# A change to a kernel

A Trainium2 kernel in raw Bass. Each change is traced through the code before it is run; then its result is given, and at the end why.

## The kernel

This version passes the check below. Parts that the changes do not touch are left out, as marked.

~~~python
from contextlib import ExitStack
import concourse.bass as bass
from concourse import mybir
F32 = mybir.dt.float32
BF16 = mybir.dt.bfloat16
I32 = mybir.dt.int32
U32 = mybir.dt.uint32
ALU = mybir.AluOpType
ACT = mybir.ActivationFunctionType
AX_X = mybir.AxisListType.X
P = 128
QUAD = 4
NQ = P // QUAD
SLOTS = 8
UN = 4
GNN_EPS = 1e-7
LN_EPS = 1e-5
C_RSTD, C_NMR, C_W1, C_W2, C_TOKEN, C_POS1, C_POS2, C_SPARE = range(P, P + 8)
W_A = P + 8
C_Z, C_Y = P + 8, P + 8 + P
W_B = C_Y + P
NOWHERE = 1 << 20
def build(nc, x, adj, eW, Wx, Wh, b, gate_w, gate_b, w1, b1, w2, b2, gamma, beta, out):
    NE, _, F = w1.shape
    NBLK = P + NE
    NQUAD = NBLK // QUAD
    RING = 6
    NIT = NBLK + 8
    NIN = NBLK + 4
    PAIRS = NE // 2
    REGION = P * P + 2 * P
    TAIL = PAIRS * REGION
    SHIFT = 4096
    ROWS = TAIL + NE * P
    with ExitStack() as ctx:
        def sb(name, shape, dt=F32):
            return ctx.enter_context(nc.sbuf_tensor(name, shape, dt))
        front = ExitStack()
        def fsb(name, shape, dt=F32):
            return front.enter_context(nc.sbuf_tensor(name, shape, dt))
        def sem(name):
            return ctx.enter_context(nc.semaphore(name))
        bank = [ctx.enter_context(nc.psum_tensor(f"bank{i}", [P, 512], F32)) for i in range(8)]
# ... lines 44 to 98 left out
        AX = fsb("AX", [P, P, P])
        HT = fsb("HT", [P, 2, QUAD * P])
# ... lines 101 to 104 left out
        den = fsb("den", [P, QUAD])
        hot = fsb("hot", [P, 2, (QUAD + 1) * 2 * NE], BF16)
        picked = fsb("picked", [P, QUAD * 2, NE])
        x1T = fsb("x1T", [P, 2, QUAD * P])
        bnb = fsb("bnb", [P, SLOTS, QUAD, 6])
        mv = fsb("mv", [P, SLOTS, QUAD, 2])
        nrm = fsb("nrm", [P, SLOTS, QUAD])
        sc = fsb("sc", [P, 5, 2 * QUAD])
        scq = fsb("scq", [P, SLOTS, QUAD])
        bnb2 = fsb("bnb2", [P, 2, QUAD, 6])
        ve2 = fsb("ve2", [P, 2, QUAD])
        lgs = fsb("lgs", [P, 2, QUAD, NE])
        mvs = fsb("mvs", [P, 2, QUAD, 2])
        mx8 = fsb("mx8", [P, 2, QUAD, 8])
        ix8 = fsb("ix8", [P, 2, QUAD, 8], U32)
        s_ld = [sem(f"s_ld{i}") for i in range(SLOTS)]
        s_x2 = [sem(f"s_x2{i}") for i in range(UN)]
        s_w = sem("s_w")
        s_const = sem("s_const")
        s_scq = sem("s_scq")
        s_prep = sem("s_prep")
        s_prepe = sem("s_prepe")
        s_bn = sem("s_bn")
        s_st = sem("s_st")
        s_pc = sem("s_pc")
        s_xs = sem("s_xs")
        s_m1 = sem("s_m1")
        s_ae = sem("s_ae")
        s_rn = sem("s_rn")
        s_th = sem("s_th")
        s_ht = sem("s_ht")
        s_x1 = sem("s_x1")
        s_b2 = sem("s_b2")
        s_v2 = sem("s_v2")
        s_pr = sem("s_pr")
        s_r2 = sem("s_r2")
        s_keep = sem("s_keep")
        s_xt = sem("s_xt")
        s_xe = sem("s_xe")
        s_lg = sem("s_lg")
        s_l1 = sem("s_l1")
        s_l2 = sem("s_l2")
        s_mx = sem("s_mx")
        s_ix = sem("s_ix")
        s_kt = sem("s_kt")
        s_fill = sem("s_fill")
        s_fv = sem("s_fv")
        s_sct = [sem(f"s_sct{i}") for i in range(SLOTS)]
        s_dd, s_ex, s_w1, s_hot, s_nm, s_cnt, s_pos, s_sel, s_red, s_d, s_den, s_chain = (
            sem("s_" + k) for k in ("dd", "ex", "w1", "hot", "nm", "cnt", "pos", "sel", "red", "d", "den", "chain"))
        padded, starts, tables = sem("padded"), sem("starts"), sem("tables")
        padded_b, coded, s_row = sem("padded_b"), sem("coded"), sem("s_row")
        r_w, r_c, r_pool, r_b2, w2_ok = (sem(k) for k in ("r_w", "r_c", "r_pool", "r_b2", "w2_ok"))
        dram_a = nc.dram_tensor("rows_by_first", [ROWS, W_A], F32)
        dram_b = nc.dram_tensor("rows_by_second", [ROWS, W_B], F32)
        x_bt = x.rearrange("b l d -> l b d")
        a_bt = adj.rearrange("b l m -> l b m")
        block = front.enter_context(nc.Block())
        def hold(eng, semaphore, value):
            value = value if isinstance(value, int) else eng.to_reg(value)
            eng.wait_ge(s_const, 1)
            eng.wait_ge(semaphore, value)
        regs = {}
        def numbers(eng, table, most=NE - 1):
            n = regs[id(eng)] = regs.get(id(eng), 0) + 1
            four = [eng.alloc_register(f"expert{n}_{j}") for j in range(QUAD)]
            eng.reg_load(four, table)
            return [bass.RuntimeValue.of_register_unchecked(k).with_bounds(min_val=0, max_val=most) for k in four]
        def pad(eng, e0):
            for e in (e0, e0 + 4):
                for row in numbers(eng, padi[0:1, e:e + 4], ROWS - P):
                    eng.dma_start(dram_a.ap()[bass.ds(row, P), :], filler[:, 0:W_A]).then_inc(padded, 16)
        def pad_b(eng):
            for e in range(0, NE, 4):
                for row in numbers(eng, padi[0:1, NE + e:NE + e + 4], ROWS - P):
                    eng.dma_start(dram_b.ap()[bass.ds(row, P), :], filler[:, :]).then_inc(padded_b, 16)
        limit = {}
        def scatter(dst, idx, src, n):
            return nc.gpsimd.indirect_dma_start(dst, bass.IndirectOffsetOnAxis(ap=idx, axis=0), src, None,
                                                bounds_check=limit[n], oob_is_err=False)
        def beyond(q, n):
            return not (isinstance(q, int) and q < n)
        def quads(eng, body, n=UN):
            for u in range(n):
                body(u, u)
            with eng.Fori(1, NQ // n) as J:
                for u in range(n):
                    body(n * J + u, u)
        @block.sync
        def _(sp):
            for dst, src in ((eW_sb[:, :], eW), (Wx_sb[:, :], Wx), (Wh_sb[:, :], Wh),
                             (gw_sb[:, :], gate_w), (bcol[:, :], b.rearrange("(u o) -> u o", o=1)),
                             (gb_bc[:, :], gate_b.rearrange("(o e) -> o e", o=1).broadcast_to([P, NE]))):
                sp.dma_start(dst, src).then_inc(s_w, 16)
            def batches(q, u):
                if beyond(q, SLOTS):
                    sp.wait_ge(s_m1, q - SLOTS + 1)
                sp.dma_start(xq[:, u, :].rearrange("p (b d) -> p b d", b=QUAD),
                             x_bt[:, bass.ds(QUAD * q, QUAD), :]).then_inc(s_ld[u], 16)
                sp.dma_start(aq[:, u, :].rearrange("p (b d) -> p b d", b=QUAD),
                             a_bt[:, bass.ds(QUAD * q, QUAD), :]).then_inc(s_ld[u], 16)
            def tiles(q, u):
                if beyond(q, UN):
                    sp.wait_ge(s_x1, q - UN + 1)
                sp.dma_start(x2r[:, u, :].rearrange("p (i d) -> p i d", i=QUAD),
                             x[:, bass.ds(QUAD * q, QUAD), :]).then_inc(s_x2[u], 16)
            def filled(dst, w, n):
                return sp.dma_start(dst.rearrange("(i p) w -> p i w", p=P),
                                    filler[:, 0:w].rearrange("p (o w) -> p o w", o=1).broadcast_to([P, n, w]))
            quads(sp, batches, SLOTS)
            for u in range(UN):
                tiles(u, u)
            for k in range(3):
                sp.dma_start(b2k[k * NE:(k + 1) * NE, :], b2).then_inc(r_b2, 16)
            sp.dma_start(W2[:, :, :, :], w2.rearrange("e (c f) h -> f e c h", c=2)).then_inc(r_b2, 16)
            sp.wait_ge(s_fv, 1)
            filled(dram_a.ap()[TAIL:ROWS, :], W_A, NE).then_inc(s_fill, 16)
            for u in range(UN):
                tiles(UN + u, u)
            filled(dram_b.ap()[TAIL:ROWS, :], W_B, NE).then_inc(s_fill, 16)
            sp.dma_start(W1b[:, :, 0:F], w1.rearrange("e h f -> h e f")).then_inc(r_w, 16)
            for c in range(2):
                sp.dma_start(W1b[:, :, F + c], b1.rearrange("e (c f) -> c f e", c=2)[c],
                             allow_slow_non_contiguous=True).then_inc(r_w, 16)
            for dst, src in ((gm_bc, gamma), (bt_bc, beta)):
                sp.dma_start(dst[:, :], src.rearrange("(o e) -> o e", o=1).broadcast_to([P, P])).then_inc(r_w, 16)
            with sp.Fori(2, NQ // UN) as J:
                for u in range(UN):
                    tiles(UN * J + u, u)
            sp.wait_ge(starts, 1)
            pad(sp, 0)
        @block.gpsimd
        def _(pool):
            g = nc.gpsimd
            g.memset(ident[:, :], 0.0).then_inc(s_pc, 1)
            g.memset(mhalf[:, :], -0.5)
            g.memset(eps_ln[:, :], LN_EPS)
            pool.wait_ge(s_pc, 1)
            g.affine_select(out=ident[:, :], in_=ident[:, :], compare_op=ALU.not_equal, fill=1.0, base=0,
                            pattern=[[-1, P]], channel_multiplier=1).then_inc(s_pc, 1)
            pool.wait_ge(s_pc, 2)
            g.tensor_scalar(center[:, :], ident[:, :], -1.0 / P, None, ALU.add).then_inc(s_const, 1)
            g.memset(filler[:, :], 0.0).then_inc(s_pc, 1)
            pool.wait_ge(s_pc, 3)
            g.iota(filler[:, C_TOKEN:C_TOKEN + 1].bitcast(I32), [[0, 1]], base=NOWHERE, channel_multiplier=1)
            g.iota(filler[:, C_POS2:C_POS2 + 1].bitcast(I32), [[0, 1]], base=NOWHERE,
                   channel_multiplier=1).then_inc(s_fv, 1)
            g.memset(st[:, :, :, C_SPARE], 0.0).then_inc(s_row, 1)
            def scale(q, u):
                if u % 2 == 0:
                    return
                n = 3 * ((q + 1) // 2)
                pool.wait_ge(s_st, q + 1)
                g.tensor_tensor(sc[:, 1, :], mv[:, u - 1:u + 1, :, 1].rearrange("p u j -> p (u j)"), eps_ln[:, :], ALU.add)
                g.tensor_scalar(sc[:, 0, :], nrm[:, u - 1:u + 1, :].rearrange("p u j -> p (u j)"), GNN_EPS, None,
                                ALU.max).then_inc(s_pc, 1)
                pool.wait_ge(s_pc, n + 1)
                g.tensor_tensor(sc[:, 2, :], sc[:, 0, :], sc[:, 1, :], ALU.mult).then_inc(s_pc, 1)
                pool.wait_ge(s_pc, n + 2)
                g.tensor_tensor(sc[:, 3, :], sc[:, 0, :], sc[:, 2, :], ALU.mult).then_inc(s_pc, 1)
                pool.wait_ge(s_pc, n + 3)
                if beyond(q, SLOTS):
                    pool.wait_ge(s_xs, q - SLOTS + 1)
                g.tensor_tensor(scq[:, u - 1:u + 1, :].rearrange("p u j -> p (u j)"), sc[:, 3, :], mhalf[:, :],
                                ALU.pow).then_inc(s_scq, 2)
            def rstd(q, u):
                h = u % 2
                pool.wait_ge(s_v2, q + 1)
                g.tensor_tensor(st[:, u, :, C_RSTD], ve2[:, h, :], mhalf[:, 0:QUAD], ALU.pow).then_inc(s_r2, 1)
            def send(q, u):
                hold(pool, s_d, q + 1)
                for j in range(QUAD):
                    scatter(dram_a.ap(), st[:, u, j, C_POS1:C_POS1 + 1].bitcast(I32), st[:, u, j, :],
                            ROWS).then_inc(s_sct[u], 16)
            quads(pool, scale, SLOTS)
            pool.wait_ge(s_row, 1)
            for n in (P * P, ROWS):
                limit[n] = pool.to_reg(n - 1)
            g.memset(ones[:, :], 1.0).then_inc(r_pool, 1)
            g.memset(tri[:, :], 1.0).then_inc(r_pool, 1)
            g.memset(posr[:, :, :, :], 0.0).then_inc(r_pool, 1)
            pool.wait_ge(r_pool, 3)
            g.affine_select(out=tri[:, :], in_=tri[:, :], compare_op=ALU.is_gt, fill=0.0, base=0,
                            pattern=[[1, P]], channel_multiplier=-1)
            g.iota(iota_e[:, :], [[0, 2 * QUAD], [1, NE]], base=0, channel_multiplier=0,
                   allow_small_or_imprecise_dtypes=True)
            ends = posr[:, 1, QUAD, :].rearrange("p (r k o) -> p r k o", r=2, o=2)
            g.iota(ends[:, :, :, 0], [[0, 2], [REGION, PAIRS]], base=0, channel_multiplier=0,
                   allow_small_or_imprecise_dtypes=True)
            g.iota(ends[:, :, :, 1], [[0, 2], [-REGION, PAIRS]], base=1 - REGION, channel_multiplier=0,
                   allow_small_or_imprecise_dtypes=True).then_inc(r_pool, 1)
            g.iota(tok[:, :], [[1, P]], base=0, channel_multiplier=P).then_inc(r_pool, 1)
            pool.wait_ge(r_pool, 5)
            g.tensor_copy(base[:, :], posr[:, 1, QUAD, :]).then_inc(r_c, 1)
            def rest():
                g.iota(iota_b[:, :], [[P, 2]], base=0, channel_multiplier=1,
                       allow_small_or_imprecise_dtypes=True)
                g.memset(et_pe[:, :, :], 0)
                g.memset(et_act[:, :, :], 0)
                g.memset(sel[:, :, :], 0.0).then_inc(r_pool, 1)
                pool.wait_ge(r_pool, 6)
                for k in range(3):
                    g.affine_select(out=sel[:, :, :], in_=sel[:, :, :], compare_op=ALU.not_equal, fill=1.0,
                                    base=-NE * k, pattern=[[-1, NE], [0, P]],
                                    channel_multiplier=1).then_inc(r_pool, 1)
                    pool.wait_ge(r_pool, 7 + k)
            rest()
            def turn(q, u):
                if beyond(q, 1):
                    rstd(q - 1, (u - 1) % SLOTS)
                if beyond(q, 3):
                    send(q - 3, (u - 3) % SLOTS)
            quads(pool, turn, SLOTS)
            rstd(NQ - 1, SLOTS - 1)
            for k in range(3):
                send(NQ - 3 + k, SLOTS - 3 + k)
        @block.tensor
        def _(pe):
            mm = nc.tensor.matmul
            pe.wait_ge(s_w, 16 * 6)
            pe.wait_ge(s_const, 1)
# ... lines 326 to 330 left out
            def agg(q, u):
                pe.wait_ge(s_xs, q + 1)
                if beyond(q, 2):
                    pe.wait_ge(s_ae, q - 1)
                for j in range(QUAD):
                    i = mm(ps_agg[u % 2][:, j * P:(j + 1) * P], xs[:, u % 2, j * P:(j + 1) * P],
                           aq[:, u, j * P:(j + 1) * P], start=True, stop=True)
                i.then_inc(s_m1, 1)
            def turn_h(q, u):
                if beyond(q, 1):
                    pe.wait_ge(s_x1, q)
                for j in range(QUAD):
                    i = nc.tensor.transpose(ps_ht[:, j * P:(j + 1) * P], HT[:, u % 2, j * P:(j + 1) * P], ident[:, :])
                i.then_inc(s_ht, 1)
            def turn_x(q, u):
                pe.wait_ge(s_x1, q + 1)
                if beyond(q, 1):
                    pe.wait_ge(s_xe, q)
                for j in range(QUAD):
                    i = nc.tensor.transpose(ps_xt[:, j * P:(j + 1) * P], st[:, u % SLOTS, j, 0:P],
                                            ident[:, :])
                i.then_inc(s_xt, 1)
            def logits(q, u):
                pe.wait_ge(s_xe, q + 1)
                if beyond(q, 1):
                    pe.wait_ge(s_l1, q)
                for j in range(QUAD):
                    i = mm(ps_lg[:, j * NE:(j + 1) * NE], x1T[:, u % 2, j * P:(j + 1) * P], gwc[:, :],
                           start=True, stop=True)
                i.then_inc(s_lg, 1)
            def count(q, u):
                pe.wait_ge(s_hot, q + 1)
                if beyond(q, 2):
                    pe.wait_ge(s_pos, q - 1)
                o, w = ps_agg[u % 2], 2 * NE
                m = hot[:, u % 2, w:]
                mm(o[:, 0:5 * w], ones[:, :], hot[:, u % 2, :], start=True, stop=False, skip_group_check=True)
                mm(o[:, 0:4 * w], tri[:, :], m, start=False, stop=False, skip_group_check=True)
                for k in range(3, 0, -1):
                    i = mm(o[:, (5 - k) * w:5 * w], ones[:, :], m[:, 0:k * w], start=False, stop=k == 1,
                           skip_group_check=True)
                i.then_inc(s_cnt, 1)
            def fresh(q, u):
                return mm(ps_rnn[u % 2][:, :], Ec[:, :], AX[:, bass.ds(QUAD * q, QUAD), :], start=True, stop=True,
                          skip_group_check=True)
            def steps(q, u):
                for k in range(QUAD):
                    if k or beyond(q, 1):
                        pe.wait_ge(s_th, QUAD * q + k)
                        h = (u if k else u - 1) % 2
                        mm(ps_rnn[u % 2][:, k * P:(k + 1) * P], Wh_sb[:, :],
                           HT[:, h, ((k - 1) % QUAD) * P:((k - 1) % QUAD + 1) * P], start=False, stop=True,
                           skip_group_check=True).then_inc(s_rn, 1)
                    if k == 0 and not (isinstance(q, int) and q == NQ - 1):
                        fresh(q + 1, u + 1)
                    if k == 1 and beyond(q, 1):
                        turn_h(q - 1, u - 1)
                    if k == 2 and beyond(q, 3):
                        count(q - 3, u - 3)
                    if k == 2 and beyond(q, 2):
                        logits(q - 2, u - 2)
                    if k == 3 and beyond(q, 1):
                        turn_x(q - 1, u - 1)
            quads(pe, agg, SLOTS)
            pe.wait_ge(s_ae, NQ)
            fresh(0, 0).then_inc(s_rn, 1)
            for u in range(SLOTS):
                steps(u, u)
            with pe.Fori(1, NQ // SLOTS - 1) as J:
                for u in range(SLOTS):
                    steps(SLOTS * J + u, u)
            for u in range(SLOTS):
                steps(NQ - SLOTS + u, u)
            pe.wait_ge(s_th, P)
            turn_h(NQ - 1, UN - 1)
            count(NQ - 3, UN - 3)
            logits(NQ - 2, UN - 2)
            turn_x(NQ - 1, SLOTS - 1)
            logits(NQ - 1, UN - 1)
            count(NQ - 2, UN - 2)
            count(NQ - 1, UN - 1)
            pe.wait_ge(coded, 1)
            for r in range(2):
# ... lines 414 to 418 left out
        def _(act):
            a = nc.scalar.activation
            act.wait_ge(s_prep, 1)
            nc.scalar.copy(eWcT[:, :], bank[7][:, 0:P]).then_inc(s_prepe, 1)
            act.wait_ge(s_prep, 2)
            nc.scalar.copy(Ec[:, :], bank[7][:, P:2 * P])
            nc.scalar.copy(gwc[:, :], bank[7][:, 2 * P:2 * P + NE]).then_inc(s_prepe, 1)
            def scaled(q, u):
                act.wait_ge(s_scq, q + 1)
                act.wait_ge(s_ld[u], 32 * (q - u) // SLOTS + 32)
                if beyond(q, 2):
                    act.wait_ge(s_m1, q - 1)
                for j in range(QUAD):
                    i = a(xs[:, u % 2, j * P:(j + 1) * P], xq[:, u, j * P:(j + 1) * P], ACT.Identity,
                          scale=scq[:, u, j:j + 1])
                i.then_inc(s_xs, 1)
            def agg_out(q, u):
                act.wait_ge(s_m1, q + 1)
                nc.scalar.copy(AX[:, :, bass.ds(QUAD * q, QUAD)],
                               ps_agg[u % 2][:, :].rearrange("p (b t) -> p t b", b=QUAD)).then_inc(s_ae, 1)
            def first(q, u):
                scaled(q, u)
                if beyond(q, 1):
                    agg_out(q - 1, u - 1)
            def x1T_out(q, u):
                act.wait_ge(s_xt, q + 1)
                if beyond(q, 2):
                    act.wait_ge(s_lg, q - 1)
                nc.scalar.copy(x1T[:, u % 2, :], ps_xt[:, :]).then_inc(s_xe, 1)
            def exps(q, u):
                act.wait_ge(s_dd, q + 1)
                if beyond(q, 2):
                    act.wait_ge(s_w1, q - 1)
                a(ex[:, u % 2, :], dd[:, u % 2, :], ACT.Exp).then_inc(s_ex, 1)
            def steps(q, u):
                for k in range(QUAD):
                    if k == 0 and beyond(q, 2):
                        act.wait_ge(s_ht, q - 1)
                    act.wait_ge(s_rn, QUAD * q + k + 1)
                    a(HT[:, u % 2, k * P:(k + 1) * P], ps_rnn[u % 2][:, k * P:(k + 1) * P], ACT.Tanh,
                      bias=bcol[:, :]).then_inc(s_th, 1)
                    if k == 0 and beyond(q, 2):
                        x1T_out(q - 2, u - 2)
                    if k == 1 and beyond(q, 3):
                        exps(q - 3, u - 3)
            quads(act, first, SLOTS)
            agg_out(NQ - 1, UN - 1)
            quads(act, steps)
            exps(NQ - 3, UN - 3)
            x1T_out(NQ - 2, UN - 2)
            x1T_out(NQ - 1, UN - 1)
            exps(NQ - 2, UN - 2)
            exps(NQ - 1, UN - 1)
            act.wait_ge(starts, 1)
            pad(act, 8)
        @block.vector
        def _(dve):
            v = nc.vector
            def stats(q, u):
                dve.wait_ge(s_ld[u], 32 * (q - u) // SLOTS + 32)
                if beyond(q, SLOTS):
                    dve.wait_ge(s_scq, q - u % 2 - SLOTS + 2)
                for j in range(QUAD):
                    i = v.bn_stats(bnb[:, u, j, :], xq[:, u, j * P:(j + 1) * P])
                i.then_inc(s_bn, 1)
                dve.wait_ge(s_bn, q + 1)
                v.tensor_reduce(nrm[:, u, :], aq[:, u, :].rearrange("p (b d) -> p b d", b=QUAD), AX_X, ALU.add)
                for j in range(QUAD):
                    i = v.bn_aggr(mv[:, u, j, :], bnb[:, u, j, :])
                i.then_inc(s_st, 1)
            def tile_a(q, u):
                dve.wait_ge(s_ht, q + 1)
                dve.wait_ge(s_x2[u % UN], 16 * (q - u % UN) // UN + 16)
                if beyond(q, SLOTS):
                    dve.wait_ge(s_sct[u], 64 * (q - u) // SLOTS)
                v.tensor_tensor(st[:, u, :, 0:P], ps_ht[:, :].rearrange("p (i d) -> p i d", i=QUAD),
                                x2r[:, u % UN, :].rearrange("p (i d) -> p i d", i=QUAD), ALU.add).then_inc(s_x1, 1)
            def tile_b(q, u):
                dve.wait_ge(s_x1, q + 1)
                for j in range(QUAD):
                    i = v.bn_stats(bnb2[:, u % 2, j, :], st[:, u, j, 0:P])
                i.then_inc(s_b2, 1)
            def tile_b2(q, u):
                if beyond(q, 2):
                    hold(dve, s_nm, q - 1)
                hold(dve, s_b2, q + 1)
                for j in range(QUAD):
                    i = v.bn_aggr(mvs[:, u % 2, j, :], bnb2[:, u % 2, j, :])
                i.then_inc(s_pr, 1)
            def tile_b3(q, u):
                dve.wait_ge(s_pr, q + 1)
                if beyond(q, 2):
                    dve.wait_ge(s_r2, q - 1)
                v.tensor_scalar(ve2[:, u % 2, :], mvs[:, u % 2, :, 1], LN_EPS, None, ALU.add).then_inc(s_v2, 1)
            def gate_1(q, u):
                h = u % 2
                dve.wait_ge(s_lg, q + 1)
                dve.wait_ge(s_r2, q + 1)
                v.tensor_tensor(lgs[:, h, :, :], ps_lg[:, 0:QUAD * NE].rearrange("p (i e) -> p i e", i=QUAD),
                                st[:, u, :, C_RSTD:C_RSTD + 1].broadcast_to([P, QUAD, NE]), ALU.mult).then_inc(s_l1, 1)
                v.scalar_tensor_tensor(out=st[:, u, :, C_NMR], in0=mvs[:, h, :, 0], scalar=-1.0,
                                       in1=st[:, u, :, C_RSTD], op0=ALU.mult, op1=ALU.mult).then_inc(s_nm, 1)
            def gate_2(q, u):
                h = u % 2
                dve.wait_ge(s_l1, q + 1)
                v.tensor_tensor(lgs[:, h, :, :], lgs[:, h, :, :],
                                gb_bc[:, :].rearrange("p (o e) -> p o e", o=1).broadcast_to([P, QUAD, NE]),
                                ALU.add).then_inc(s_l2, 1)
            def gate_3(q, u):
                h = u % 2
                if beyond(q, 2):
                    hold(dve, s_hot, q - 1)
                hold(dve, s_l2, q + 1)
                for j in range(QUAD):
                    i = v.max(mx8[:, h, j, :], lgs[:, h, j, :])
                i.then_inc(s_mx, 1)
            def gate_4(q, u):
                h = u % 2
                hold(dve, s_mx, q + 1)
                for j in range(QUAD):
                    i = v.max_index(ix8[:, h, j, :], mx8[:, h, j, :], lgs[:, h, j, :])
                i.then_inc(s_ix, 1)
                if beyond(q, 2):
                    dve.wait_ge(s_ex, q - 1)
                v.tensor_tensor(dd[:, h, :], mx8[:, h, :, 1], mx8[:, h, :, 0], ALU.subtract).then_inc(s_dd, 1)
            def gate_5(q, u):
                h = u % 2
                dve.wait_ge(s_ix, q + 1)
                if beyond(q, 2):
                    dve.wait_ge(s_cnt, q - 1)
                v.tensor_tensor(hot[:, h, 2 * NE:].rearrange("p (j r e) -> p j r e", j=QUAD, r=2),
                                ix8[:, h, :, 0:2].rearrange("p j (r o) -> p j r o", o=1)
                                .broadcast_to([P, QUAD, 2, NE]),
                                iota_e[:, :].rearrange("p (j r e) -> p j r e", j=QUAD, r=2),
                                ALU.is_equal).then_inc(s_hot, 1)
            def soft_1(q, u):
                dve.wait_ge(s_ex, q + 1)
                if beyond(q, 1):
                    dve.wait_ge(s_w1, q)
                v.tensor_scalar(den[:, :], ex[:, u % 2, :], 1.0, None, ALU.add).then_inc(s_den, 1)
            def soft_2(q, u):
                dve.wait_ge(s_den, 2 * q + 1)
                v.reciprocal(st[:, u, :, C_W1], den[:, :]).then_inc(s_den, 1)
            def soft_3(q, u):
                dve.wait_ge(s_den, 2 * q + 2)
                v.tensor_tensor(st[:, u, :, C_W2], st[:, u, :, C_W1], ex[:, u % 2, :], ALU.mult).then_inc(s_w1, 1)
            def place_1(q, u):
                h = u % 2
                dve.wait_ge(s_cnt, q + 1)
                if beyond(q, 1):
                    dve.wait_ge(s_sel, q)
                v.tensor_tensor(posr[:, h, :, :],
                                ps_agg[h][:, 0:(QUAD + 1) * 2 * NE].rearrange("p (j k) -> p j k", j=QUAD + 1),
                                posr[:, 1 - h, QUAD:QUAD + 1, :].broadcast_to([P, QUAD + 1, 2 * NE]),
                                ALU.add).then_inc(s_pos, 1)
            def place_2(q, u):
                h = u % 2
                dve.wait_ge(s_pos, q + 1)
                if beyond(q, 1):
                    dve.wait_ge(s_d, q)
                v.tensor_tensor(picked[:, :, :], posr[:, h, 0:QUAD, :].rearrange("p j (r e) -> p (j r) e", r=2),
                                hot[:, h, 2 * NE:].rearrange("p (k e) -> p k e", e=NE), ALU.mult).then_inc(s_sel, 1)
            def place_3(q, u):
                v.tensor_copy(st[:, u, :, C_TOKEN].bitcast(I32), tok[:, bass.ds(QUAD * q, QUAD)])
                dve.wait_ge(s_sel, q + 1)
                v.tensor_reduce(st[:, u, :, C_POS1:C_POS2 + 1].bitcast(I32),
                                picked[:, :, :].rearrange("p (j r) e -> p j r e", r=2), AX_X, ALU.max,
                                apply_absolute_value=True).then_inc(s_d, 1)
            n = [0]
            def link(i):
                n[0] += 1
                i.then_inc(s_chain, 1)
                dve.wait_ge(s_chain, n[0])
# ... lines 592 to 594 left out
            B = 3 * NE
# ... lines 596 to 610 left out
            def centre_1(q, u):
                if beyond(q, 1):
                    dve.wait_ge(w2_ok, 3 * q)
                v.tensor_reduce(w2m[:, :], w2v[:, bass.ds(q, 1), :], AX_X, ALU.add).then_inc(w2_ok, 1)
            def centre_2(q, u):
                dve.wait_ge(w2_ok, 3 * q + 1)
                v.tensor_scalar(w2m[:, :], w2m[:, :], -1.0 / P, None, ALU.mult).then_inc(w2_ok, 1)
            def centre_3(q, u):
                dve.wait_ge(w2_ok, 3 * q + 2)
                w = w2v[:, bass.ds(q, 1), :].rearrange("p o f -> p (o f)")
                v.tensor_scalar(w, w, w2m[:, :], None, ALU.add).then_inc(w2_ok, 1)
            def turn(q, u):
                order = ((tile_a, 1), (soft_1, 3), (tile_b, 1), (soft_2, 3), (place_1, 3), (tile_b2, 1), (place_2, 3),
                         (soft_3, 3), (tile_b3, 1), (gate_1, 2), (place_3, 3), (gate_2, 2), (gate_3, 2),
                         (centre_1, 0), (gate_4, 2), (centre_2, 0), (gate_5, 2), (centre_3, 0))
                for part, lag in order:
                    if beyond(q, lag) and not (isinstance(q, int) and q - lag >= NQ):
                        part(q - lag, (u - lag) % SLOTS)
            quads(dve, turn, SLOTS)
            for q in range(NQ, NQ + 3):
                turn(q, q % SLOTS)
            dve.wait_ge(s_d, NQ)
            final = posr[:, (NQ - 1) % 2, QUAD, :]
            pads = padi[:, :].rearrange("p (k o) -> p k o", o=2)
            ends = final[0:1, :].rearrange("p (k o) -> p k o", o=2)
            v.tensor_copy(pads[:, :, 0], ends[:, :, 0])
            v.tensor_scalar(pads[:, :, 1], ends[:, :, 1], -1.0, float(1 - P), ALU.mult, ALU.add).then_inc(starts, 1)
            link(v.memset(zeros[:, :], 0.0))
            link(v.memset(stride[:, :, :, :], float(SHIFT)))
            link(v.tensor_tensor(cnt[:, :], final, base[:, :], ALU.subtract))
            link(v.tensor_scalar(cnti[:, :], cnt[:, :], float(P - 1), None, ALU.add))
            link(v.tensor_scalar(nbi[:, :], cnti[:, :], 7, None, ALU.arith_shift_right))
            link(v.tensor_copy(nb[:, :, :].rearrange("p r e -> p (r e)"), nbi[:, :]))
            for r in range(2):
                link(v.tensor_tensor_scan(iend[:, r, :], nb[:, r, :], zeros[:, :], 0.0, ALU.add, ALU.add))
            halves = nb[:, :, :].rearrange("p r (k o) -> p r k o", o=2)
            link(v.tensor_tensor(stride[:, :, :, 0], halves[:, :, :, 0], halves[:, :, :, 1], ALU.add))
            link(v.tensor_scalar(stride[:, :, :, 0], stride[:, :, :, 0], -1.0, float(REGION // P + SHIFT), ALU.mult,
                                 ALU.add))
            every = [P, 2, 2, NE]
            link(v.tensor_tensor(past[:, :, :, :],
                                 iota_b[:, :].rearrange("p (r c e) -> p r c e", r=1, e=1).broadcast_to(every),
                                 iend[:, :, :].rearrange("p r (c e) -> p r c e", c=1).broadcast_to(every), ALU.is_ge))
            link(v.tensor_tensor(past[:, :, :, :], past[:, :, :, :],
                                 stride[:, :, :, :].rearrange("p r (c k) o -> p r c (k o)", c=1).broadcast_to(every), ALU.mult))
            link(v.tensor_reduce(code[:, :, :], past[:, :, :, :], AX_X, ALU.add))
            v.tensor_tensor(code[:, :, :], code[:, :, :],
                            iota_b[:, :].rearrange("p (r c) -> p r c", r=1).broadcast_to([P, 2, 2]),
                            ALU.add).then_inc(coded, 1)
            dve.wait_ge(coded, 2)
            link(v.tensor_copy(vi[:, :, :], bank[7][0:1, :].rearrange("p (r i) -> p r i", r=2)[:, :, 0:NIN]))
            link(v.tensor_scalar(ei[:, :, :], vi[:, :, :], SHIFT.bit_length() - 1, None, ALU.arith_shift_right))
            v.tensor_scalar(si[:, :, :], vi[:, :, :], SHIFT - 1, None, ALU.bitwise_and)
            v.tensor_scalar(et_act[:, :, 0:NIN], ei[:, :, :], NE - 1, None, ALU.min)
            link(v.tensor_scalar(et_pe[:, :, 2:NIN + 2], ei[:, :, :], NE - 1, None, ALU.min))
            v.tensor_scalar(sti[:, :, :], si[:, :, :], float(P), None, ALU.mult).then_inc(tables, 1)
        front.close()
        R = sb("R", [P, RING, QUAD, W_B])
        xT = sb("xT", [P, 2, QUAD * P])
        wr = sb("wr", [P, 2, QUAD, F + 2])
        hs = sb("hs", [P, 2, 2, 2 * P])
        fsc = sb("fsc", [P, 2, QUAD])
        fst = sb("fst", [P, QUAD, 6])
        fmv = sb("fmv", [P, QUAD, 2])
        fve = sb("fve", [P, QUAD])
        fsd = sb("fsd", [P, QUAD])
        frs = sb("frs", [P, QUAD])
        e_beta = sem("e_beta")
        e_ld = [sem(f"e_ld{i}") for i in range(RING)]
        e_sc = [sem(f"e_sc{i}") for i in range(RING)]
        e_z, e_zt, e_xe, e_wc, e_h, e_r0, e_r1, e_o, e_acc, e_bn, e_ag, e_ve, e_sd, e_f1, e_f2, e_fin, e_rs = (
            sem("e_" + k) for k in ("z", "zt", "xe", "wc", "h", "r0", "r1", "o", "acc", "bn", "ag", "ve", "sd", "f1",
                                    "f2", "fin", "rs"))
        out_rows = out.rearrange("b l d -> (b l) d")
        ps_z, ps_h, ps_o = bank[0], (bank[1:3], bank[3:5]), bank[5:7]
        scrap = sb("scrap", [P, 1])
        def loads_of(r, G, u):
            return 64 * (G - u) // RING + 64
        with nc.Block() as block:
            def passes(eng, body):
                for r in range(2):
                    n = NQUAD // RING
                    for u in range(RING):
                        body(r, u, u + NQUAD * r, u, False)
                    with eng.Fori(1, n - 1) as J:
                        for u in range(RING):
                            body(r, RING * J + u, RING * J + u + NQUAD * r, u, False)
                    for u in range(RING):
                        q = NQUAD - RING + u
                        body(r, q, q + NQUAD * r, u, u == RING - 1)
            @block.sync
            def _(sp):
                def quad(r, q, G, u, last):
                    if not (isinstance(G, int) and G < RING):
                        sp.wait_ge(e_sc[u], 64 * (G - u) // RING)
                    rows = numbers(sp, sti[0:1, r, bass.ds(QUAD * q, QUAD)], ROWS - P)
                    for j, row in enumerate(rows):
                        if r == 0:
                            sp.dma_start(R[:, u, j, 0:W_A], dram_a.ap()[bass.ds(row, P), :]).then_inc(e_ld[u], 16)
                        else:
                            sp.dma_start(R[:, u, j, :], dram_b.ap()[bass.ds(row, P), :]).then_inc(e_ld[u], 16)
                sp.wait_ge(tables, 1)
                for u in range(SLOTS):
                    sp.wait_ge(s_sct[u], 64 * NQ // SLOTS)
                sp.wait_ge(s_fill, 32)
                sp.wait_ge(padded, 16 * NE)
                for r in range(2):
                    if r == 0:
                        for u in range(RING):
                            quad(r, u, u, u, False)
                        pad_b(sp)
                    else:
                        sp.wait_ge(padded_b, 16 * NE)
                        for u in range(RING):
                            sp.wait_ge(e_sc[u], 64 * NQUAD // RING)
                    with sp.Fori(1 - r, NQUAD // RING) as J:
                        for u in range(RING):
                            quad(r, RING * J + u, RING * J + u + NQUAD * r, u, False)
                for u in range(RING):
                    sp.wait_ge(e_sc[u], 64 * 2 * NQUAD // RING)
            @block.gpsimd
            def _(pool):
                g = nc.gpsimd
                def quad(r, q, G, u, last):
                    for j in range(QUAD):
                        if r == 0:
                            if j == 0:
                                hold(pool, e_beta, G + 1)
                            if j % 2 == 0:
                                hold(pool, e_acc, 2 * G + j // 2 + 1)
                            scatter(dram_b.ap(), R[:, u, j, C_POS2:C_POS2 + 1].bitcast(I32), R[:, u, j, :],
                                    ROWS).then_inc(e_sc[u], 16)
                        else:
                            if j == 0:
                                hold(pool, e_fin, G - NQUAD + 1)
                            scatter(out_rows, R[:, u, j, C_TOKEN:C_TOKEN + 1].bitcast(I32), R[:, u, j, C_Y:W_B],
                                    P * P).then_inc(e_sc[u], 16)
                passes(pool, quad)
            @block.tensor
            def _(pe):
                mm = nc.tensor.matmul
                pe.wait_ge(r_w, 16 * 5)
                pe.wait_ge(r_pool, 9)
                pe.wait_ge(w2_ok, 3 * NQ)
                pe.wait_ge(tables, 1)
                def turn(r, G, u):
                    if r:
                        pe.wait_ge(e_ld[u], loads_of(r, G, u))
                    else:
                        pe.wait_ge(e_z, G + 1)
                    if not (isinstance(G, int) and G < 1):
                        pe.wait_ge(e_xe, G)
                    for j in range(QUAD):
                        i = nc.tensor.transpose(ps_z[:, j * P:(j + 1) * P], R[:, u, j, C_Z:C_Y],
                                                ident[:, :])
                    i.then_inc(e_zt, 1)
                def first(G, u, h):
                    if h == 0:
                        pe.wait_ge(e_xe, G + 1)
                    pe.wait_ge(e_wc, 2 * G + h + 1)
                    for c in range(2):
                        for j in range(2 * h, 2 * h + 2):
                            i = mm(ps_h[c][h][:, (j % 2) * P:(j % 2 + 1) * P], wr[:, u % 2, j, c * P:(c + 1) * P],
                                   xT[:, u % 2, j * P:(j + 1) * P], start=True, stop=True)
                    i.then_inc(e_h, 1)
                def second(r, G, h, e):
                    n = 2 * G + h
                    if not (isinstance(G, int) and G < 1):
                        pe.wait_ge(e_acc, n - 1)
                    if not r:
                        pe.wait_ge(e_r0, n + 1)
                    pe.wait_ge(e_r1, n + 1)
                    for k in range(2):
                        o = ps_o[h][:, k * P:(k + 1) * P]
                        mm(o, sel[:, bass.ds(e[k], 1), :].rearrange("p o m -> p (o m)"), b2s[:, :], start=True,
                           stop=False, skip_group_check=True)
                        for c in range(2):
                            i = mm(o, hs[:, h, c, k * P:(k + 1) * P],
                                   W2[:, bass.ds(e[k], 1), c, :].rearrange("p o f -> p (o f)"), start=False,
                                   stop=c == 1, skip_group_check=True)
                    i.then_inc(e_o, 1)
                def experts(r, q):
                    return numbers(pe, et_pe[0:1, r, bass.ds(QUAD * q, QUAD)])
                def quad(r, q, G, u, last):
                    start = isinstance(q, int) and q == 0
                    if start:
                        turn(r, G, u)
                    first(G, u, 0)
                    e = experts(r, q)
                    if not start:
                        second(r, G - 1, 1, e[0:2])
                    first(G, u, 1)
                    if not last:
                        turn(r, G + 1, (u + 1) % RING)
                    second(r, G, 0, e[2:4])
                    if last:
                        second(r, G, 1, experts(r, q + 1))
                passes(pe, quad)
            @block.scalar
            def _(act):
                a = nc.scalar.activation
                act.wait_ge(tables, 1)
                act.wait_ge(r_w, 16 * 5)
                def turn_out(G, u):
                    act.wait_ge(e_zt, G + 1)
                    nc.scalar.copy(xT[:, u % 2, :], ps_z[:, :]).then_inc(e_xe, 1)
                def weights(r, q, G, u, j, e):
                    if j == 0 and not (isinstance(G, int) and G < 2):
                        act.wait_ge(e_h, 2 * G - 2)
                        if r == 0 or (isinstance(q, int) and q < 2):
                            act.wait_ge(e_r0, 2 * G - 2)
                        act.wait_ge(e_r1, 2 * G - 2)
                    i = nc.scalar.copy(wr[:, u % 2, j, :], W1b[:, bass.ds(e, 1), :].rearrange("p o f -> p (o f)"))
                    if j % 2:
                        i.then_inc(e_wc, 1)
                def relu(r, G, u, h):
                    n = 2 * G + h
                    act.wait_ge(e_h, n + 1)
                    if not (isinstance(G, int) and G < 1):
                        act.wait_ge(e_o, n - 1)
                    for c in range(2) if r else range(1, 2):
                        for k in range(2):
                            i = a(hs[:, h, c, k * P:(k + 1) * P], ps_h[c][h][:, k * P:(k + 1) * P], ACT.Relu,
                                  bias=wr[:, u % 2, 2 * h + k, F + c:F + c + 1])
                    i.then_inc(e_r1, 1)
                def root(G):
                    n = G - NQUAD
                    act.wait_ge(e_ve, n + 1)
                    if not (isinstance(n, int) and n < 1):
                        act.wait_ge(e_rs, n)
                    a(fsd[:, :], fve[:, :], ACT.Sqrt).then_inc(e_sd, 1)
                def experts(r, q):
                    return numbers(act, et_act[0:1, r, bass.ds(QUAD * q, QUAD)])
                def quad(r, q, G, u, last):
                    start = isinstance(q, int) and q == 0
                    if start:
                        for j, e in enumerate(experts(r, q)):
                            weights(r, q, G, u, j, e)
                        turn_out(G, u)
                    e = None if last else experts(r, q + 1)
                    v = (u + 1) % RING
                    relu(r, G, u, 0)
                    if not last:
                        weights(r, q + 1, G + 1, v, 0, e[0])
                        weights(r, q + 1, G + 1, v, 1, e[1])
                    relu(r, G, u, 1)
                    if not last:
                        turn_out(G + 1, v)
                        weights(r, q + 1, G + 1, v, 2, e[2])
                        weights(r, q + 1, G + 1, v, 3, e[3])
                    if r == 1 and not start:
                        root(G - 1)
                    if last and r == 1:
                        root(G)
                passes(act, quad)
            @block.vector
            def _(dve):
                v = nc.vector
                dve.wait_ge(r_w, 16 * 5)
                def zed(r, G, u):
                    dve.wait_ge(e_ld[u], loads_of(r, G, u))
                    for j in range(QUAD):
                        i = v.tensor_scalar(R[:, u, j, C_Z:C_Y], R[:, u, j, 0:P],
                                            R[:, u, j, C_RSTD:C_RSTD + 1], R[:, u, j, C_NMR:C_NMR + 1],
                                            ALU.mult, ALU.add)
                    i.then_inc(e_z, 1)
                def relu(G, u, h):
                    n = 2 * G + h
                    dve.wait_ge(e_h, n + 1)
                    if not (isinstance(G, int) and G < 1):
                        dve.wait_ge(e_o, n - 1)
                    for k in range(2):
                        i = v.tensor_scalar(hs[:, h, 0, k * P:(k + 1) * P], ps_h[0][h][:, k * P:(k + 1) * P],
                                            wr[:, u % 2, 2 * h + k, F:F + 1], 0.0, ALU.add, ALU.max)
                    i.then_inc(e_r0, 1)
                def share(r, G, u, h):
                    dve.wait_ge(e_o, 2 * G + h + 1)
                    w = C_W2 if r else C_W1
                    for k in range(2):
                        j = 2 * h + k
                        y = R[:, u, j, C_Y:W_B]
                        i = v.scalar_tensor_tensor(out=y, in0=ps_o[h][:, k * P:(k + 1) * P],
                                                   scalar=R[:, u, j, w:w + 1],
                                                   in1=y if r else R[:, u, j, C_Z:C_Y], op0=ALU.mult,
                                                   op1=ALU.add)
                    i.then_inc(e_acc, 1)
                def norm_a(G, u):
                    m = G - NQUAD
                    hold(dve, e_acc, 2 * G + 2)
                    for j in range(QUAD):
                        i = v.bn_stats(fst[:, j, :], R[:, u, j, C_Y:W_B])
                    i.then_inc(e_bn, 1)
                    hold(dve, e_bn, m + 1)
                    v.memset(scrap[:, :], 0.0)
                    for j in range(QUAD):
# ... lines 906 to 909 left out
                def norm_b(G, u):
                    m = G - NQUAD
                    y = R[:, u, :, C_Y:W_B]
                    v.tensor_tensor(y, y, gm_bc[:, :].rearrange("p (o d) -> p o d", o=1).broadcast_to([P, QUAD, P]),
# ... lines 914 to 923 left out
                def add_beta(G, u):
                    dve.wait_ge(e_z, G + 1)
                    x1 = R[:, u, :, 0:P]
                    v.tensor_tensor(x1, x1, bt_bc[:, :].rearrange("p (o d) -> p o d", o=1).broadcast_to([P, QUAD, P]),
                                    ALU.add).then_inc(e_beta, 1)
                def quad(r, q, G, u, last):
                    start = isinstance(q, int) and q == 0
                    before = (u - 1) % RING
                    if start and r == 0:
                        zed(r, G, u)
                    if not last and r == 0:
                        zed(r, G + 1, (u + 1) % RING)
                    if not r:
                        relu(G, u, 0)
                    if not start:
                        share(r, G - 1, before, 1)
                        if r:
                            norm_a(G - 1, before)
                    if not r:
                        relu(G, u, 1)
                        add_beta(G, u)
                    share(r, G, u, 0)
                    if r and not start:
                        norm_b(G - 1, before)
                    if last:
                        share(r, G, u, 1)
                        if r:
                            norm_a(G, u)
                            norm_b(G, u)
                passes(dve, quad)
_INS = ['x', 'adj', 'L0_gnn_e_weight', 'L0_gnn_Wx', 'L0_gnn_Wh', 'L0_gnn_b', 'L0_ffn_gate_w', 'L0_ffn_gate_b',
        'L0_ffn_w1', 'L0_ffn_b1', 'L0_ffn_w2', 'L0_ffn_b2', 'L0_ffn_gamma', 'L0_ffn_beta']
def kernel(**inputs):
# ... lines 957 to 962 left out
    for name in _INS:
        a = _np.ascontiguousarray(inputs[name])
        arrays[f"in_{name}_dram"] = a
        args.append(nc.dram_tensor(f"in_{name}_dram", a.shape, _mybir.dt.from_np(a.dtype), kind="ExternalInput").ap())
    args.append(nc.dram_tensor("out_0_dram", inputs['x'].shape, F32, kind="ExternalOutput").ap())
# ... lines 968 to 971 left out
~~~

## The check

Each version is built for the chip and then run in the instruction-level simulator with its race detector on. The run must end, and the outputs must be finite and agree with the reference within bounds. A version can fail by a data race, a semaphore race, a deadlock, NaN or inf, wrong values, a read of memory that it has not written, or a refusal by the build. The simulator fills memory that was never written with NaN and refuses most reads of bytes that still belong to an earlier tile.

## Change 1, to the kernel above

~~~diff
--- before.py
+++ after.py
@@ -182,6 +182,11 @@
         def scatter(dst, idx, src, n):
             return nc.gpsimd.indirect_dma_start(dst, bass.IndirectOffsetOnAxis(ap=idx, axis=0), src, None,
                                                 bounds_check=limit[n], oob_is_err=False)
+        def few(n, u, j, slots, landed):
+            if j >= 2:
+                hold(nc.gpsimd, landed[u], 64 * (n - u) // slots + 16 * (j - 1))
+            elif not (isinstance(n, int) and n < 1):
+                hold(nc.gpsimd, landed[(u - 1) % slots], 64 * (n - 1 - (u - 1) % slots) // slots + 16 * (j + 3))
         def beyond(q, n):
             return not (isinstance(q, int) and q < n)
         def quads(eng, body, n=UN):
@@ -274,6 +279,7 @@
             def send(q, u):
                 hold(pool, s_d, q + 1)
                 for j in range(QUAD):
+                    few(q, u, j, SLOTS, s_sct)
                     scatter(dram_a.ap(), st[:, u, j, C_POS1:C_POS1 + 1].bitcast(I32), st[:, u, j, :],
                             ROWS).then_inc(s_sct[u], 16)
             quads(pool, scale, SLOTS)
@@ -738,11 +744,13 @@
                                 hold(pool, e_beta, G + 1)
                             if j % 2 == 0:
                                 hold(pool, e_acc, 2 * G + j // 2 + 1)
+                            few(G, u, j, RING, e_sc)
                             scatter(dram_b.ap(), R[:, u, j, C_POS2:C_POS2 + 1].bitcast(I32), R[:, u, j, :],
                                     ROWS).then_inc(e_sc[u], 16)
                         else:
                             if j == 0:
                                 hold(pool, e_fin, G - NQUAD + 1)
+                            few(G, u, j, RING, e_sc)
                             scatter(out_rows, R[:, u, j, C_TOKEN:C_TOKEN + 1].bitcast(I32), R[:, u, j, C_Y:W_B],
                                     P * P).then_inc(e_sc[u], 16)
                 passes(pool, quad)
~~~

### Trace

1. Hunks, in the diff's order.
- Hunk 1 adds `few(n, u, j, slots, landed)`. It only issues waits through `hold(nc.gpsimd, ...)` and touches no tile.
- Hunk 2 calls it in `send` before each scatter into `dram_a`, on `s_sct` with 8 slots.
- Hunk 3 calls it in the second block's `quad`, before the scatters into `dram_b` (r = 0) and into `out_rows` (r = 1), on `e_sc` with 6 slots.

2. Are the operands legal? `hold` turns a non-integer value into a register with `eng.to_reg(value)` and waits on `s_const` and then on the semaphore. Waits on a register value already occur on this queue, as in `hold(pool, s_d, q + 1)`. No new buffer appears and no operand changes memory. The main loop of `send` gains 8 × 4 = 32 holds, and DVE's loop already has 5 × 8 = 40 of them. Nothing printed shows a refusal.

3. Can a threshold be unreachable? Take `send(0, 0)`.
- j = 0 and j = 1 have no wait. j = 2 waits `s_sct[0] >= 16` and j = 3 waits `>= 32`. Two and three scatters respectively are already issued, so the possible totals are 32 and 48.
- `send(1, 1)`: j = 0 waits `s_sct[0] >= 48` and j = 1 waits `>= 64`, all four of quad 0 being issued.
- Middle trip, n = 8, u = 0: slot 7 is named, 64*(8-1-7)//8 + 48 = 48, then 64. Quad 7 issued 64 there. j = 2 waits `s_sct[0] >= 64 + 16`, with 96 issued.
- Last, n = 31, u = 7: slot 6 is at 64*24//8 + 48 = 240, then 256, which is its final total.

Every threshold is covered by DMAs already issued on the same queue. They need nothing later from Pool, so this is no deadlock.

4. The second block: `n = NQUAD // RING` and the exact loops fit NQUAD = 36.
- G = 0 is an integer and skips the first two waits.
- G = 6, u = 0: slot 5 gives 64*(6-1-5)//6 + 48 = 48.
- Across the pass boundary, G = 36, u = 0: slot 5 gives 64*30//6 + 48 = 368, then 384. Slot 5 had 6 quads × 64 = 384 issued.
- G = 71, u = 5: slot 4 gives 64*66//6 + 48 = 752, with 768 issued.

The index arithmetic is right.

5. Does any data order now depend on these waits? The slot reuse waits remain: `dve.wait_ge(s_sct[u], 64 * (q - u) // SLOTS)` in `tile_a`, and `sp.wait_ge(e_sc[u], 64 * (G - u) // RING)`. Both ask for every increment of the earlier use. The scatters keep their own waits on `s_d`, `e_acc`, `e_beta` and `e_fin`. Added waits remove no order, so no data race or wrong value arises here.

6. Is each new wait met by one definite set of increments? At `send(0, 0)`, j = 2, scatters 0 and 1 are both in flight, each with `.then_inc(s_sct[u], 16)`, and Pool waits for 16. The intended meaning is that scatter 0 has landed. The Trainium skill's DMA page says that such a +16 is sixteen separate +1 writes by engines that finish independently, and that with two DMAs in flight on one semaphore the later one's early completions can fill the count. So 9 from scatter 0 and 7 from scatter 1 reach 16 with neither complete. Sharing the Pool queue does not close this: the same page says that nothing orders DMAs across the sixteen engines.

7. Do the old waits have this form? `s_ld` is waited at whole 32s, `e_ld` and `s_sct` at whole 64s, and `padded` at 16 * NE. For `s_sct[u]`, the next use comes only after `tile_a` for that slot, then `s_d`, then `send`, so no later increment is in flight while the whole total is awaited. The new waits at +16, +32 and +48 are the first to stop inside a group. Only the +64 wait at j = 1 takes a whole group, with no later increment on that slot yet issued.

8. The same pattern follows in the second block: G = 0, j = 2 waits `e_sc[0] >= 16` while scatters 0 and 1 can both be outstanding. `hold(pool, e_acc, ...)` orders producers, not the landing of scatter 0, and does not close it. The first place met is `send(0, 0)`, j = 2.

9. Forecast: thresholds are reachable and data ordering is unchanged, so values would come out right. The partial waits on a semaphore shared by in-flight DMAs are ambiguous, and with the race detector on a semaphore race is the likely first failure. The doubt is whether the detector counts same-queue Pool DMAs as ordered, which would let the version pass.

Verdict before the run: it fails with a semaphore race (chance of passing: 36 in 100).

### Result

The version failed with a semaphore race.

~~~text
SemaphoreRace: Pool (I-503) waits for semaphore $142 s_sct0 >= 16, which can be met by Pool (I-499) (incremented it to 16) and also by Pool (I-500) (incremented it to 32): on hardware the wait may pass after either.
~~~

## Trying a fix

Step 6 found it: Pool's wait for s_sct0 >= 16 (I-503) precedes scatter 2 while I-499 and I-500 share that semaphore. Step 8's e_sc waits repeat it. The repair must bound flights at two using complete totals; correcting `few` mends all three callers.

~~~diff
--- before.py
+++ after.py
@@ -184,8 +184,8 @@
                                                 bounds_check=limit[n], oob_is_err=False)
         def few(n, u, j, slots, landed):
-            if j >= 2:
-                hold(nc.gpsimd, landed[u], 64 * (n - u) // slots + 16 * (j - 1))
-            elif not (isinstance(n, int) and n < 1):
-                hold(nc.gpsimd, landed[(u - 1) % slots], 64 * (n - 1 - (u - 1) % slots) // slots + 16 * (j + 3))
+            if j == 2:
+                hold(nc.gpsimd, landed[u], 64 * (n - u) // slots + 32)
+            elif j == 0 and not (isinstance(n, int) and n < 1):
+                hold(nc.gpsimd, landed[(u - 1) % slots], 64 * (n - 1 - (u - 1) % slots) // slots + 64)
         def beyond(q, n):
             return not (isinstance(q, int) and q < n)
~~~

Before j = 2 Pool waits for both issued scatters of the slot, and before j = 0 for all four of the previous slot. Each threshold then equals everything issued on its semaphore, and later increments follow the wait. At most two scatters stay in flight. No semaphore is added and there are fewer register holds. The thresholds need only issued DMAs, so a deadlock is unlikely; a second fault hidden in the loops or the second block is the remaining risk. Chance of passing: 90 in 100.

The patched version passed the check.

The run confirms that waits for complete totals satisfy the check; it was not made on a chip. The patch cures the fault and keeps the bound of two, but orders more than that bound needs: scatter 2 now waits for scatter 1 too, so the overlap between pairs is given up. Separate semaphores for even and odd scatters would also make each count a complete total, without that extra order. No run tested the `e_sc` waits alone.

## Why change 1 failed

By the Trainium skill's DMA page, a Pool DMA's completion is sixteen independent +1 writes, so a count is definite only when it takes in every DMA on its semaphore that can be in flight before the DMAs it counts have landed.

On a chip the wait could pass early, but by the printed code it only throttles: slot reuse waits for whole groups of 64, so data would likely stay right (not run). Whether a looser throttle could overfill the descriptor rings is not shown.

The trace in hindsight. Step 6 decided it, and step 7 rightly separated the old whole-group waits from the new ones inside a group.

Recounted, these hold: 48 and 64 at n = 8; 240 and 256 at n = 31; 368 and 384 at G = 36; 752 and 768 at G = 71; 32 and 40 holds. NQUAD = 36 in step 4 needs NE = 16, whose shape is not printed, though the sixteen DMAs that the two `pad` calls issue match `padded` at 16 * NE.

The result settles the doubt in step 9: for a wait on the semaphore they share, the completions of same-queue Pool DMAs in flight together are not counted as ordered. Step 8's second place, on `e_sc`, was named by no message; the patched version changes it through the shared `few`.

To carry over. When a change adds a wait for part of the DMAs that increment one semaphore, check whether a later DMA on it can be in flight before the awaited ones have landed; if so, the count names no particular DMA, even on one queue.
